# Reload of the node features and the layer-normed activations moved into the attention output stage

A Trainium2 kernel in raw Bass, reviewed for correctness before it was run.

## The reference

~~~python
import numpy as np
import jax
import jax.numpy as jnp
def _softmax(x, axis=-1):
    return jax.nn.softmax(x, axis=axis)
def _gelu(x):
    return jax.nn.gelu(x, approximate=True)
def _silu(x):
    return jax.nn.silu(x)
def _sigmoid(x):
    return jax.nn.sigmoid(x)
def _layernorm(x, axis=-1, eps=1e-05):
    m = jnp.mean(x, axis=axis, keepdims=True)
    v = jnp.var(x, axis=axis, keepdims=True)
    return (x - m) / jnp.sqrt(v + eps)
def _scatter_add(tgt, idx, src, axis=0):
    return tgt.at[idx].add(src)
def _segment_sum(src, seg, n):
    return jax.ops.segment_sum(src, seg, n)
kernel_name = 'mk_gnn_preln_d2_gnn_r8_0f2cad'
def setup_inputs(seed: int=0):
    np.random.seed(seed)
    _w = jnp.asarray
    def _rec_inputs():
        import jax
        import jax.numpy as jnp
        _gk = jax.random.key(seed)
        x = -0.000202 + 1 * jax.random.normal(jax.random.fold_in(_gk, 1), (12500, 64), jnp.float32)
        _s = jax.random.randint(jax.random.fold_in(_gk, 2), (200000,), 0, 12500, jnp.int32)
        _d = jax.random.randint(jax.random.fold_in(_gk, 3), (200000,), 0, 12500, jnp.int32)
        _loop = jnp.arange(12500, dtype=jnp.int32)
        src = jnp.concatenate([_s, _d, _loop])
        dst = jnp.concatenate([_d, _s, _loop])
        _o = jnp.argsort(dst, stable=True)
        src = src[_o]
        dst = dst[_o]
        edge_attr_64 = -6.74381e-05 + 0.999835 * jax.random.normal(jax.random.fold_in(_gk, 12), (412500, 64), jnp.float32)
        edge_type_10 = jax.random.randint(jax.random.fold_in(_gk, 14), (412500,), 0, 10, jnp.int32)
        edge_type_8 = jax.random.randint(jax.random.fold_in(_gk, 15), (412500,), 0, 8, jnp.int32)
        return (x, src, dst, edge_attr_64, edge_type_10, edge_type_8)
    x, src, dst, edge_attr_64, edge_type_10, edge_type_8 = _rec_inputs()
    def _L0_gnn_setup():
        import jax, jax.numpy as jnp
        import numpy as np
        NEG_SLOPE = 0.01
        N_NODES = 12500
        N_EDGES = 156250
        N_REL = 10
        D = 64
        key = jax.random.key(seed)
        ks = jax.random.split(key, 8)
        return {'nfeat': jax.random.normal(ks[0], (N_NODES, D), dtype=jnp.float32), 'efeat': jax.random.normal(ks[1], (N_EDGES, D), dtype=jnp.float32), 'relation_weight': jax.random.normal(ks[2], (N_REL, D, D), dtype=jnp.float32) * (1.0 / np.sqrt(D)), 'res_fc_w': jax.random.normal(ks[3], (D, D), dtype=jnp.float32) * (1.0 / np.sqrt(D)), 'res_fc2_w': jax.random.normal(ks[4], (D, D), dtype=jnp.float32) * (1.0 / np.sqrt(D)), 'src': jax.random.randint(ks[5], (N_EDGES,), 0, N_NODES, dtype=jnp.int32), 'dst': jnp.sort(jax.random.randint(ks[6], (N_EDGES,), 0, N_NODES, dtype=jnp.int32)), 'etype': jax.random.randint(ks[7], (N_EDGES,), 0, N_REL, dtype=jnp.int32)}
    _L0_gnn_all = _L0_gnn_setup()
    _L0_gnn_in = {k: v for k, v in _L0_gnn_all.items() if k in ('relation_weight', 'res_fc_w', 'res_fc2_w')}
    del _L0_gnn_all
    def _L1_gnn_setup():
        import jax, jax.numpy as jnp
        import numpy as np
        N_NODES = 6250
        N_EDGES = 200000
        D = 64
        R = 8
        def _rgcn_layer(x, edge_index, edge_type, W, root, bias):
            src, dst = (edge_index[0], edge_index[1])
            h = jnp.einsum('nd,rdf->rnf', x, W)
            msg = h[edge_type, src]
            agg = jax.ops.segment_sum(msg, dst, num_segments=x.shape[0])
            return agg + x @ root + bias
        key = jax.random.key(seed)
        ks = jax.random.split(key, 9)
        adj = jax.random.randint(ks[0], (2, N_EDGES), 0, N_NODES, dtype=jnp.int32)
        features = jax.random.normal(ks[1], (N_NODES, D), dtype=jnp.float32)
        edge_type = jax.random.randint(ks[2], (N_EDGES,), 0, R, dtype=jnp.int32)
        s = 1.0 / np.sqrt(D)
        W1 = jax.random.normal(ks[3], (R, D, D), dtype=jnp.float32) * s
        root1 = jax.random.normal(ks[4], (D, D), dtype=jnp.float32) * s
        b1 = jnp.zeros((D,), dtype=jnp.float32)
        W2 = jax.random.normal(ks[5], (R, D, D), dtype=jnp.float32) * s
        root2 = jax.random.normal(ks[6], (D, D), dtype=jnp.float32) * s
        b2 = jnp.zeros((D,), dtype=jnp.float32)
        return {'adj': adj, 'features': features, 'edge_type': edge_type, 'W1': W1, 'root1': root1, 'b1': b1, 'W2': W2, 'root2': root2, 'b2': b2}
    _L1_gnn_all = _L1_gnn_setup()
    _L1_gnn_in = {k: v for k, v in _L1_gnn_all.items() if k in ('W1', 'root1', 'b1', 'W2', 'root2', 'b2')}
    del _L1_gnn_all
    return {'x': x, 'src': src, 'dst': dst, 'edge_attr_64': edge_attr_64, 'edge_type_10': edge_type_10, 'edge_type_8': edge_type_8, 'L0_gnn_relation_weight': _L0_gnn_in['relation_weight'], 'L0_gnn_res_fc_w': _L0_gnn_in['res_fc_w'], 'L0_gnn_res_fc2_w': _L0_gnn_in['res_fc2_w'], 'L1_gnn_W1': _L1_gnn_in['W1'], 'L1_gnn_root1': _L1_gnn_in['root1'], 'L1_gnn_b1': _L1_gnn_in['b1'], 'L1_gnn_W2': _L1_gnn_in['W2'], 'L1_gnn_root2': _L1_gnn_in['root2'], 'L1_gnn_b2': _L1_gnn_in['b2']}
def reference(x, src, dst, edge_attr_64, edge_type_10, edge_type_8, L0_gnn_relation_weight, L0_gnn_res_fc_w, L0_gnn_res_fc2_w, L1_gnn_W1, L1_gnn_root1, L1_gnn_b1, L1_gnn_W2, L1_gnn_root2, L1_gnn_b2):
    import jax
    import jax.numpy as jnp
    def _L0_gnn_ref(nfeat, efeat, relation_weight, res_fc_w, res_fc2_w, src, dst, etype):
        import jax, jax.numpy as jnp
        import numpy as np
        NEG_SLOPE = 0.01
        N_NODES = 12500
        N_EDGES = 156250
        N_REL = 10
        D = 64
        n = nfeat.shape[0]
        proj = jnp.einsum('ni,rio->nro', nfeat, relation_weight)
        t_r = proj[src, etype]
        h_r = proj[dst, etype]
        att = jnp.sum(t_r * jnp.tanh(h_r + efeat), axis=-1)
        seg_max = jax.ops.segment_max(att, dst, num_segments=n)
        ex = jnp.exp(att - seg_max[dst])
        seg_sum = jax.ops.segment_sum(ex, dst, num_segments=n)
        a = ex / seg_sum[dst]
        h_nb = jax.ops.segment_sum(nfeat[src] * a[:, None], dst, num_segments=n)
        out = jax.nn.leaky_relu((nfeat + h_nb) @ res_fc_w.T, NEG_SLOPE) + jax.nn.leaky_relu(nfeat * h_nb @ res_fc2_w.T, NEG_SLOPE)
        return out
    def _L1_gnn_ref(adj, features, edge_type, W1, root1, b1, W2, root2, b2):
        import jax, jax.numpy as jnp
        import numpy as np
        N_NODES = 6250
        N_EDGES = 200000
        D = 64
        R = 8
        def _rgcn_layer(x, edge_index, edge_type, W, root, bias):
            src, dst = (edge_index[0], edge_index[1])
            h = jnp.einsum('nd,rdf->rnf', x, W)
            msg = h[edge_type, src]
            agg = jax.ops.segment_sum(msg, dst, num_segments=x.shape[0])
            return agg + x @ root + bias
        x = _rgcn_layer(features, adj, edge_type, W1, root1, b1)
        x = jax.nn.relu(x)
        x = _rgcn_layer(x, adj, edge_type, W2, root2, b2)
        return x
    edge_index = jnp.stack([src, dst])
    h = jnp.maximum(_layernorm(x, axis=-1), 0.0)
    x = x + _L0_gnn_ref(h, edge_attr_64, L0_gnn_relation_weight, L0_gnn_res_fc_w, L0_gnn_res_fc2_w, src, dst, edge_type_10)
    h = jnp.maximum(_layernorm(x, axis=-1), 0.0)
    x = x + _L1_gnn_ref(edge_index, h, edge_type_8, L1_gnn_W1, L1_gnn_root1, L1_gnn_b1, L1_gnn_W2, L1_gnn_root2, L1_gnn_b2)
    return x
_drawn_inputs = setup_inputs
def setup_inputs(seed=0):
    import zlib
    import numpy as np
    out = dict(_drawn_inputs(seed))
    spreads = {'L1_gnn_b1': (0.0, 0.661), 'L1_gnn_b2': (0.0, 2.0)}
    factors = {}
    for name, (base, spread) in spreads.items():
        noise = np.random.default_rng([zlib.crc32(name.encode()), seed]).standard_normal(out[name].shape)
        drawn = base * np.exp(spread * noise) if base else spread * noise
        out[name] = jnp.asarray(drawn.astype(out[name].dtype))
    for name, factor in factors.items():
        out[name] = (out[name] * factor).astype(out[name].dtype)
    return out
~~~

## The kernel before

This version passed the check below.

Parts that the change does not touch are left out, as marked.

~~~python
from contextlib import ExitStack
import concourse.bass as bass
from concourse import mybir
F32 = mybir.dt.float32
I32 = mybir.dt.int32
BF16 = mybir.dt.bfloat16
ALU = mybir.AluOpType
ACT = mybir.ActivationFunctionType
AX = mybir.AxisListType
RMAX = bass.bass_isa.ReduceOp.max
P = 128
D = 64
GT = 4
BT = 8
BE = BT * P
W = 64
SLOTS = 4
NEG_MASK = -1e30
NEG_START = -1e28
TINY = 1e-30
LN_EPS = 1e-5
LEAK = 0.01
# ... lines 23 to 118 left out
def edge_indices(nc, sem, sh, m, local, engines, src, dst, type0, type1):
    NG = -(-sh.NB // P)
# ... lines 121 to 131 left out
    def sb(name, shape, dt):
        return local.enter_context(nc.sbuf_tensor(name, shape, dt))
# ... lines 134 to 142 left out
    ps = [local.enter_context(nc.psum_tensor(f"ps_turn{n}", [P, 4, P], F32)) for n in range(2)]
    def take(eng, copy, g, t):
        n = rows_of[g]
        eng.wait_ge(turned, BT * g + t + 1)
        rows_i = turned_rows[g % 2]
        if g >= 2:
# ... lines 149 to 200 left out
    def index(g):
        n, q = rows_of[g], g % 2
        dve.wait_ge(loaded[q], sum(loads_of[q:g + 1:2]))
        if g >= 2:
            dve.wait_ge(turned, BT * (g - 1))
            dve.wait_ge(stored[q], 80 * (g // 2))
        r_src, r_dst, r_t0, r_t1 = (t[0:n, :] for t in raws[q])
# ... lines 208 to 264 left out
    def tensor_piece(g):
# ... lines 266 to 272 left out
        for t in range(BT):
# ... lines 274 to 276 left out
            for a in range(4):
                last = nc.tensor.transpose(ps[t % 2][:, a, 0:n], vals[g % 2][0:n, a, t * P:(t + 1) * P],
                                           m.ident[0:n, 0:n])
            last.then_inc(turned, 1)
    work.before = {"sync": sync_before, "vector": vector_before}
    work.piece = {"sync": sync_piece, "vector": vector_piece, "scalar": scalar_piece, "gpsimd": gpsimd_piece,
                  "tensor": tensor_piece}
    work.after = {"sync": sync_after, "vector": vector_after, "gpsimd": gpsimd_after}
    return work
def load_nodes(eng, sh, dst, dram, loaded):
    whole = sh.N // P
    eng.dma_start(dst[:, 0:whole, :], dram[0:whole * P, :].rearrange("(t p) d -> p t d", p=P)).then_inc(loaded, 16)
    eng.dma_start(dst[0:sh.N - whole * P, whole, :], dram[whole * P:sh.N, :]).then_inc(loaded, 16)
def layernorm_relu(nc, sem, sh, name, h, x, scratch, x_dram=None):
    made, root = sem(f"{name}_made"), sem(f"{name}_root")
    cleared, loaded = (sem(f"{name}_{x}") if x_dram is not None else None for x in ("cleared", "loaded"))
    with ExitStack() as local:
        def sb(what):
            return local.enter_context(nc.sbuf_tensor(f"{name}_{what}", [P, sh.NT], F32))
        mean, var, std, rstd = sb("mean"), sb("var"), sb("std"), sb("rstd")
        wide = [P, sh.NT, D]
        with nc.Block() as block:
            @block.sync
            def _(sp):
                if x_dram is not None:
                    sp.wait_ge(cleared, 1)
                    load_nodes(sp, sh, x, x_dram, loaded)
            @block.vector
            def _(dve):
                v = nc.vector
                if x_dram is not None:
                    v.memset(x[:, sh.N // P:sh.NT, :], 0.0).then_inc(cleared, 1)
                    dve.wait_ge(loaded, 32)
                v.tensor_reduce(mean[:, :], x[:, :, :], AX.X, ALU.add).then_inc(made, 1)
# ... lines 311 to 329 left out
def relation_table(nc, sem, sh, m, name, table, weights, n_rel, h=None, with_h=False, root=None, bias=None,
                   beside=None, h_dram=None):
    wide = (2 * D) if with_h else D
    off = wide - D
    per_bank = n_rel // 2 if n_rel * D > 512 else n_rel
    banks = n_rel // per_bank
    w_in, w_split, tops_ready, rest_ready, mid_ready, low_ready, projected, rows_ready = (
        sem(f"{name}_{x}") for x in ("weights", "w_split", "tops", "rest", "mid", "low", "projected", "rows"))
    staged, turned = (sem(f"{name}_{x}") if h is not None else None for x in ("staged", "turned"))
    rooted, sums_ready = (sem(f"{name}_{x}") if root is not None else None for x in ("rooted", "sums"))
    copies_ready = sem(f"{name}_copies") if with_h else None
    stored = [sem(f"{name}_stored{q}") for q in range(2)]
    h_kept = sem(f"{name}_h_kept") if h_dram is not None else None
    beside = beside or Beside(0)
    n_mat = n_rel + (root is not None)
    with ExitStack() as local:
        def sb(what, shape, dt=F32):
            return local.enter_context(nc.sbuf_tensor(f"{name}_{what}", shape, dt))
        def psum(what, lanes, n):
            return [local.enter_context(nc.psum_tensor(f"{name}_{what}{q}", [lanes, 512], F32)) for q in range(n)]
# ... lines 350 to 357 left out
        ps_w = [psum(f"ps_w{u}", P, banks) for u in range(2)]
        ps_r = psum("ps_r", D, 2) if root is not None else None
        def columns(g):
            return bass.ds(g.number * (GT * P), GT * P)
        with nc.Block() as block:
            @block.sync
            def _(sp):
                for half in range(2):
                    lanes = slice(half * D, half * D + D)
                    sp.dma_start(w[lanes, 0:n_rel, :], weights.rearrange("r i o -> i r o")).then_inc(w_in, 16)
                    if root is not None:
                        sp.dma_start(w[lanes, n_rel, :], root).then_inc(w_in, 16)
                if root is not None:
                    sp.dma_start(b_root[:, :], bias.rearrange("(o a) -> o a", a=1)).then_inc(w_in, 16)
                def step(g):
                    g = g.back(1)
                    if not g.exists():
                        return
                    sp.wait_ge(rows_ready, g.count() * GT)
                    if with_h:
                        sp.wait_ge(copies_ready, g.count())
                    sp.dma_start(table[columns(g), :, :].rearrange("(t p) r d -> p t (r d)", p=P),
                                 rows[:, g.slot, :, :, :].rearrange("p t r d -> p t (r d)")
                                 ).then_inc(stored[g.slot], 16)
                beside.start("sync")
                if h_dram is not None:
                    sp.dma_start(h_dram.rearrange("(t p) d -> p t d", p=P), h[:, :, :]).then_inc(h_kept, 16)
                each_group(sp, sh, step, drain=1, **beside.within("sync"))
                sp.wait_ge(stored[0], 16 * ((sh.NG + 1) // 2))
                sp.wait_ge(stored[1], 16 * (sh.NG // 2))
                if h_dram is not None:
                    sp.wait_ge(h_kept, 16)
                beside.end("sync")
            if h is not None:
                @block.gpsimd
                def _(pool):
                    each_group(pool, sh, lambda g: stage_group(
                        nc, pool, sh, m, g, h_tile, h[:, bass.ds(g.number * GT, GT), :], staged, turned),
                        **beside.within("gpsimd"))
                    beside.end("gpsimd")
            @block.tensor
            def _(pe):
                def turn(g):
                    if g.back(2).exists():
                        pe.wait_ge(rest_ready, g.back(2).count())
                    pe.wait_ge(staged, g.count())
                    hold(pe, m)
                    for u in range(GT):
                        last = nc.tensor.transpose(ps_t[g.slot][:, u * P:(u + 1) * P], h_tile[:, g.slot, u, :],
                                                   m.ident[:, :])
                    last.then_inc(turned, 1)
                def project(g):
                    pe.wait_ge(low_ready, g.count())
                    terms = ((h12, w11), (h12, w22), (h13, w31))
                    if root is not None:
                        if g.back(2).exists():
                            pe.wait_ge(sums_ready, g.back(2).count())
# ... lines 415 to 429 left out
                def step(g):
                    if h is not None and g.exists(sh.NG):
                        turn(g)
                    if g.back(1).exists():
# ... lines 434 to 437 left out
            def _(act):
                if root is not None:
                    act.wait_ge(w_in, 16 * 5)
                def split_tops(g):
                    if g.back(2).exists():
                        act.wait_ge(projected, g.back(2).count() * GT)
                    if h is not None:
                        act.wait_ge(turned, g.count())
                        for parts in (h12, h13):
                            nc.scalar.copy(parts[0:D, g.slot, :], ps_t[g.slot][:, :]).then_inc(tops_ready, 1)
# ... lines 448 to 467 left out
                def step(g):
# ... lines 469 to 471 left out
                    if with_h and g.back(1).exists():
                        copy_h(g.back(1))
                    if root is not None and g.back(1).exists():
                        start_sums(g.back(1))
                each_group(act, sh, step, drain=1, peeled=2, **beside.within("scalar"))
            @block.vector
            def _(dve):
                v = nc.vector
                def split_weights():
                    dve.wait_ge(w_in, 16 * (2 if root is None else 5))
                    v.tensor_copy(w11[:, :, :], w[:, :, :]).then_inc(w_split, 1)
                    dve.wait_ge(w_split, 1)
# ... lines 484 to 490 left out
                def split_rest(g):
                    if g.back(2).exists():
                        dve.wait_ge(low_ready, g.back(2).count())
                    dve.wait_ge(tops_ready, g.count() * 2)
                    if h is not None:
                        v.tensor_tensor(h_rest[D:P, g.slot, :], ps_t[g.slot][:, :], h12[0:D, g.slot, :],
                                        ALU.subtract).then_inc(rest_ready, 1)
# ... lines 498 to 524 left out
                split_weights()
                beside.start("vector")
                each_group(dve, sh, step, drain=1, peeled=2, **beside.within("vector"))
                beside.end("vector")
def hold(eng, m):
    eng.sem_inc(m.held)
def stage_group(nc, pool, sh, m, t, slots, source, staged, used):
    if t.back(2).exists():
        pool.wait_ge(used, t.back(2).count())
        hold(pool, m)
    nc.gpsimd.tensor_copy(slots[:, t.slot, :, :], source).then_inc(staged, 1)
def passes_of(eng, m):
    span = eng.value_load(m.span_i[0:1, 0:1], min_val=0, max_val=m.max_span)
    return eng.snap(span // W + 1)
def near_or_far(eng, m, program):
    place = eng.value_load(m.span_i[0:1, 1:2], min_val=0, max_val=m.max_place)
    with eng.If(place < P):
        program(True)
    with eng.Else():
        program(False)
def next_windows(nc, dve, sh, m, moved, j):
    nc.vector.tensor_scalar(m.base_f[:, :], m.base_f[:, :], float(W), float(sh.N), ALU.add, ALU.min
                            ).then_inc(moved, 1)
    nc.vector.tensor_scalar(m.base_i[:, :], m.base_i[:, :], W, sh.N, ALU.add, ALU.min).then_inc(moved, 1)
    dve.wait_ge(moved, (j + 1) * 2)
def first_windows(nc, sem, m, name):
    spread = sem(f"{name}_windows")
    with nc.Block() as block:
        @block.sync
        def _(sp):
            sp.dma_start(m.base_f[:, :], m.base_f_dram.rearrange("b a -> (b a)").partition_broadcast(P)
# ... lines 556 to 558 left out
def attention_edges(nc, sem, sh, m, table, edge_attr):
# ... lines 560 to 570 left out
    with ExitStack() as local:
        def sb(name, shape, dt=F32):
            return local.enter_context(nc.sbuf_tensor(name, shape, dt))
        def psum(name):
            return [local.enter_context(nc.psum_tensor(f"{name}{q}", [P, 512], F32)) for q in range(2)]
# ... lines 576 to 590 left out
        ps_turn, ps_spread = (local.enter_context(nc.psum_tensor(n, [P, 512], F32)) for n in ("ps_turn", "ps_spread"))
        ps_place = local.enter_context(nc.psum_tensor("ps_place", [P, BE], F32))
        ps_sum, ps_dst = psum("ps_sum"), psum("ps_dst")
        tiles = [P, BT, W]
        with nc.Block() as block:
            @block.sync
            def _(sp):
                def program(near_by):
                    def step(b):
                        if not b.first_use():
                            sp.wait_ge(masked_ready, b.back(SLOTS).count())
                        sp.dma_start(rows[:, b.slot, :, :].rearrange("p a t -> p (a t)"),
# ... lines 603 to 622 left out
            def _(pool):
                pool.wait_ge(cleared, 3)
                def program(near_by):
                    def step(b):
                        if not b.first_use():
                            pool.wait_ge(summed, b.back(SLOTS).count())
                        pool.wait_ge(loaded[b.slot], b.slot_count(32))
                        hold(pool, m)
                        if b.is_masked(sh):
                            return
                        if not near_by:
                            for t in range(BT):
                                nc.gpsimd.indirect_dma_start(
# ... lines 636 to 645 left out
                near_or_far(pool, m, program)
            @block.vector
            def _(dve):
                v = nc.vector
                v.memset(from_src[:, :, :, 0:D], 1.0).then_inc(cleared, 1)
                v.memset(run_max[:, :], NEG_START).then_inc(cleared, 1)
# ... lines 652 to 663 left out
                def scores(b):
# ... lines 665 to 669 left out
                    dve.wait_ge(tanh_ready, b.count())
                    if not b.is_masked(sh):
                        dve.wait_ge(src_in[b.slot], b.gathers(sh, 16 * BT))
                    e = edge[:, b.slot, :, :]
# ... lines 674 to 719 left out
                def before_tanh_far(b):
                    e = edge[:, b.slot, :, :]
                    dve.wait_ge(loaded[b.slot], b.slot_count(32))
                    if not b.is_masked(sh):
                        dve.wait_ge(dst_in[b.slot], b.gathers(sh, 16 * BT))
                    v.tensor_tensor(e, e, from_dst[:, b.slot, :, D:2 * D], ALU.add).then_inc(pre_ready, 1)
# ... lines 726 to 773 left out
                    hold(pe, m)
                    nc.tensor.transpose(ps_turn[0:W, 0:P], lane_max[:, b.slot, :], m.ident[:, :]
                                        ).then_inc(max_turned, 1)
                def sum_block(b):
                    pe.wait_ge(weight_ready, b.count())
                    if b.back(2).exists():
                        pe.wait_ge(added, b.back(2).count())
                    for t in range(BT):
                        last = nc.tensor.matmul(ps_sum[b.bank][:, 0:W], from_src[:, b.slot, t, 0:2 * D],
                                                wgt[:, b.slot, t, :], start=(t == 0), stop=(t == BT - 1))
                    last.then_inc(summed, 1)
                def pick_dst(b):
                    pe.wait_ge(picked, b.count())
                    if b.back(2).exists():
                        pe.wait_ge(pre_ready, b.back(2).count())
                    for t in range(BT):
                        last = nc.tensor.matmul(ps_dst[b.bank][:, t * D:(t + 1) * D],
                                                pick[:, b.bank, t * P:(t + 1) * P], near[:, b.slot, t, :],
                                                start=True, stop=True)
                    last.then_inc(dst_ready, 1)
                def program(near_by):
                    stages = [(turn_maxima, 2), (sum_block, 3), (spread_maxima, 2)]
                    if near_by:
                        stages = [stages[0], (spread_places, 0), *stages[1:], (pick_dst, 0)]
                    def step(b):
                        for stage, lag in stages:
                            if b.back(lag).exists(sh.NB):
                                stage(b.back(lag))
                    each_block(pe, sh, passes_of(pe, m), step, drain=3, peeled=2)
                near_or_far(pe, m, program)
def attention_output(nc, sem, sh, m, x, h, fc1, fc2):
    (w_zero, w_in, w_turned, w_ready, staged, turned, den_ready, inv_ready, nb_ready, pair_ready, pair_turned, pair_copied,
     mixed, leak_ready, kept, half_ready, x_ready) = (sem("out0_" + x) for x in (
         "w_zero", "w_in", "w_turned", "w_ready", "staged", "turned", "den", "inv", "nb", "pair", "pair_turned",
         "pair_copied", "mixed", "leak", "kept", "half", "x"))
    with ExitStack() as local:
        def sb(name, shape):
            return local.enter_context(nc.sbuf_tensor(name, shape, F32))
        def psum(name):
            return [local.enter_context(nc.psum_tensor(f"{name}{q}", [P, 512], F32)) for q in range(2)]
        w_raw, w = sb("fc_raw", [P, P]), sb("fc", [P, P])
        den, inv = sb("den", [P, 2, GT]), sb("inv", [P, 2, GT])
        nb = sb("nb", [P, 2, GT, D])
        sums_tile = sb("sums_tile", [P, 2, GT, P])
        pair, pair_t = sb("pair", [P, 2, GT, 2 * D]), sb("pair_t", [P, 2, GT * P])
        leak = sb("leak", [P, 2, GT, 2 * D])
        ps_n, ps_p, ps_m = psum("ps_nodes"), psum("ps_pair"), psum("ps_mixed")
        with nc.Block() as block:
            @block.sync
            def _(sp):
                sp.wait_ge(w_zero, 1)
                sp.dma_start(w_raw[0:D, 0:D], fc1).then_inc(w_in, 16)
                sp.dma_start(w_raw[D:P, D:P], fc2).then_inc(w_in, 16)
            @block.gpsimd
            def _(pool):
                each_group(pool, sh, lambda g: stage_group(
                    nc, pool, sh, m, g, sums_tile,
                    m.sums[:, bass.ds(g.number * (GT * P), GT * P)].rearrange("f (t p) -> f t p", p=P), staged, turned))
            @block.tensor
            def _(pe):
                pe.wait_ge(w_in, 32)
                nc.tensor.transpose(ps_m[0][:, 0:P], w_raw[:, :], m.ident[:, :]).then_inc(w_turned, 1)
                pe.wait_ge(w_ready, 1)
                def turn_sums(g):
                    if g.back(2).exists():
                        pe.wait_ge(nb_ready, g.back(2).count())
                    pe.wait_ge(staged, g.count())
                    for u in range(GT):
                        last = nc.tensor.transpose(ps_n[g.slot][:, u * P:(u + 1) * P], sums_tile[:, g.slot, u, :],
                                                   m.ident[:, :])
                    last.then_inc(turned, 1)
                def turn_pairs(g):
                    pe.wait_ge(pair_ready, g.count() * 2)
                    if g.back(2).exists():
                        pe.wait_ge(pair_copied, g.back(2).count())
                    for u in range(GT):
                        last = nc.tensor.transpose(ps_p[g.slot][:, u * P:(u + 1) * P], pair[:, g.slot, u, :],
                                                   m.ident[:, :])
                    last.then_inc(pair_turned, 1)
                def mix(g):
                    pe.wait_ge(pair_copied, g.count())
                    if g.back(2).exists():
                        pe.wait_ge(half_ready, g.back(2).count())
                    for u in range(GT):
                        last = nc.tensor.matmul(ps_m[g.slot][:, u * P:(u + 1) * P],
                                                pair_t[:, g.slot, u * P:(u + 1) * P], w[:, :], start=True, stop=True)
                    last.then_inc(mixed, 1)
                def step(g):
                    for stage, lag in ((turn_sums, 0), (turn_pairs, 1), (mix, 2)):
                        if g.back(lag).exists(sh.NG):
                            stage(g.back(lag))
                each_group(pe, sh, step, drain=2, peeled=2)
            @block.scalar
            def _(act):
                act.wait_ge(w_turned, 1)
                nc.scalar.copy(w[:, :], ps_m[0][:, 0:P]).then_inc(w_ready, 1)
                def copy_pairs(g):
                    act.wait_ge(pair_turned, g.count())
                    if g.back(2).exists():
                        act.wait_ge(mixed, g.back(2).count())
                    nc.scalar.copy(pair_t[:, g.slot, :], ps_p[g.slot][:, :]).then_inc(pair_copied, 1)
                def leaks(g):
                    act.wait_ge(mixed, g.count())
                    if g.back(2).exists():
                        act.wait_ge(kept, g.back(2).count())
                    nc.scalar.mul(leak[:, g.slot, :, :].rearrange("p t d -> p (t d)"), ps_m[g.slot][:, :], LEAK
                                  ).then_inc(leak_ready, 1)
                def step(g):
                    for stage, lag in ((copy_pairs, 1), (leaks, 2)):
                        if g.back(lag).exists(sh.NG):
                            stage(g.back(lag))
                each_group(act, sh, step, drain=2, peeled=2)
            @block.vector
            def _(dve):
                v = nc.vector
                v.memset(w_raw[:, :], 0.0).then_inc(w_zero, 1)
                def neighbours(g):
                    q = g.slot
                    hh = h[:, bass.ds(g.number * GT, GT), :]
                    sums = ps_n[q][:, :].rearrange("p (t f) -> p t f", t=GT)
                    dve.wait_ge(turned, g.count())
                    v.tensor_scalar(den[:, q, :], sums[:, :, 0], TINY, None, ALU.max).then_inc(den_ready, 1)
                    dve.wait_ge(den_ready, g.count())
                    v.reciprocal(inv[:, q, :], den[:, q, :]).then_inc(inv_ready, 1)
                    dve.wait_ge(inv_ready, g.count())
                    v.tensor_tensor(nb[:, q, :, :], sums[:, :, D:2 * D],
                                    inv[:, q, :].unsqueeze(2).to_broadcast([P, GT, D]), ALU.mult).then_inc(nb_ready, 1)
                    dve.wait_ge(nb_ready, g.count())
                    if g.back(2).exists():
                        dve.wait_ge(pair_turned, g.back(2).count())
                    v.tensor_tensor(pair[:, q, :, 0:D], hh, nb[:, q, :, :], ALU.add).then_inc(pair_ready, 1)
                    v.tensor_tensor(pair[:, q, :, D:2 * D], hh, nb[:, q, :, :], ALU.mult).then_inc(pair_ready, 1)
                def residual(g):
                    q = g.slot
                    xx = x[:, bass.ds(g.number * GT, GT), :]
                    dve.wait_ge(leak_ready, g.count())
                    v.tensor_tensor(leak[:, q, :, :], leak[:, q, :, :], ps_m[q][:, :].rearrange(
                        "p (t f) -> p t f", t=GT), ALU.max).then_inc(half_ready, 1)
                    dve.wait_ge(half_ready, g.count())
                    v.tensor_tensor(xx, xx, leak[:, q, :, 0:D], ALU.add).then_inc(x_ready, 1)
                    dve.wait_ge(x_ready, g.count())
                    v.tensor_tensor(xx, xx, leak[:, q, :, D:2 * D], ALU.add).then_inc(kept, 1)
                def step(g):
                    for stage, lag in ((neighbours, 0), (residual, 2)):
                        if g.back(lag).exists(sh.NG):
                            stage(g.back(lag))
                each_group(dve, sh, step, drain=2, peeled=2)
                dve.wait_ge(kept, sh.NG)
def relation_edges(nc, sem, sh, m, name, table):
    loaded = [sem(f"{name}_loaded{q}") for q in range(SLOTS)]
    src_in = [sem(f"{name}_src_in{q}") for q in range(SLOTS)]
    alike_ready, summed, added, moved = (sem(f"{name}_{x}") for x in (
        "alike", "summed", "added", "moved"))
    flat_table = table.rearrange("n r d -> (n r) d")
    with ExitStack() as local:
        def sb(what, shape, dt=F32):
            return local.enter_context(nc.sbuf_tensor(f"{name}_{what}", shape, dt))
        rows = sb("rows", [P, SLOTS, 4, BT], I32)
        msg = sb("msg", [P, SLOTS, BT, D])
        alike = sb("alike", [P, SLOTS, BT, W])
        ps_sum = [local.enter_context(nc.psum_tensor(f"{name}_ps{q}", [D, 512], F32)) for q in range(2)]
        tiles = [P, BT, W]
        with nc.Block() as block:
            @block.sync
            def _(sp):
                def step(b):
                    if not b.first_use():
                        sp.wait_ge(summed, b.back(SLOTS).count())
                    sp.dma_start(rows[:, b.slot, :, :].rearrange("p a t -> p (a t)"),
                                 m.rows_dram[bass.ds(b.number, 1), :, :].rearrange("b p c -> p (b c)")
                                 ).then_inc(loaded[b.slot], 16)
                each_block(sp, sh, passes_of(sp, m), step, at_end=lambda j: sp.wait_ge(summed, (j + 1) * sh.NB))
            @block.gpsimd
            def _(pool):
                def step(b):
                    if not b.first_use():
                        pool.wait_ge(summed, b.back(SLOTS).count())
                    pool.wait_ge(loaded[b.slot], b.slot_count(16))
# ... lines 952 to 959 left out
                each_block(pool, sh, passes_of(pool, m), step,
                           at_end=lambda j: pool.wait_ge(summed, (j + 1) * sh.NB))
            @block.vector
            def _(dve):
                def one_hot(b):
                    dve.wait_ge(loaded[b.slot], b.slot_count(16))
                    nc.vector.scalar_tensor_tensor(
                        alike[:, b.slot, :, :], rows[:, b.slot, 3, :].bitcast(F32).unsqueeze(2).to_broadcast(tiles),
                        m.base_f[:, bass.ds(b.number, 1)], m.iota[:, :].unsqueeze(1).to_broadcast(tiles),
                        ALU.subtract, ALU.is_equal).then_inc(alike_ready, 1)
                def add_sums(b):
# ... lines 971 to 974 left out
                    dve.wait_ge(summed, b.count())
                    nc.vector.tensor_tensor(part, part, ps_sum[b.bank][:, 0:W], ALU.add).then_inc(added, 1)
                def step(b):
                    if b.exists(sh.NB):
# ... lines 979 to 985 left out
            def _(pe):
                def step(b):
                    pe.wait_ge(alike_ready, b.count())
                    if not b.is_masked(sh):
                        pe.wait_ge(src_in[b.slot], b.gathers(sh, 16 * BT))
                    if b.back(2).exists():
# ... lines 992 to 997 left out
def output(nc, sem, sh, m, x, out):
    staged, turned, ready, stored = (sem("out_" + x) for x in ("staged", "turned", "ready", "stored"))
    whole = sh.N // (GT * P)
    with ExitStack() as local:
        sums_tile = local.enter_context(nc.sbuf_tensor("sums_tile_out", [D, 2, GT, P], F32))
        ps = [local.enter_context(nc.psum_tensor(f"out_ps{q}", [P, 512], F32)) for q in range(2)]
        with nc.Block() as block:
            @block.gpsimd
            def _(pool):
                each_group(pool, sh, lambda g: stage_group(
                    nc, pool, sh, m, g, sums_tile,
                    m.sums[0:D, bass.ds(g.number * (GT * P), GT * P)].rearrange("f (t p) -> f t p", p=P), staged, turned))
            @block.tensor
            def _(pe):
                def step(g):
                    if g.back(2).exists():
                        pe.wait_ge(ready, g.back(2).count())
                    pe.wait_ge(staged, g.count())
                    hold(pe, m)
                    for u in range(GT):
                        last = nc.tensor.transpose(ps[g.slot][:, u * D:(u + 1) * D], sums_tile[:, g.slot, u, :],
                                                   m.ident[0:D, 0:D])
                    last.then_inc(turned, 1)
                each_group(pe, sh, step)
            @block.vector
            def _(dve):
                def step(g):
                    dve.wait_ge(turned, g.count())
                    xx = x[:, bass.ds(g.number * GT, GT), :]
                    nc.vector.tensor_tensor(xx, xx, ps[g.slot][:, 0:GT * D].rearrange("p (t d) -> p t d", d=D),
                                            ALU.add).then_inc(ready, 1)
                each_group(dve, sh, step)
            @block.sync
            def _(sp):
                def step(g):
# ... lines 1033 to 1048 left out
def build(nc, x, src, dst, edge_attr, type0, type1, w_rel, fc1, fc2, w1, root1, b1, w2, root2, b2, out):
# ... lines 1050 to 1053 left out
    m.rows_dram = nc.dram_tensor("edge_rows", (sh.NB, P, 4 * BT), I32, kind="Internal").ap()
    m.near_dram = nc.dram_tensor("edge_near", (sh.NB, BE), BF16, kind="Internal").ap()
    m.near_base_dram = nc.dram_tensor("near_base_int", (sh.NB, BT), I32, kind="Internal").ap()
    m.base_i_dram = nc.dram_tensor("base_int", (sh.NB, 1), I32, kind="Internal").ap()
    m.base_f_dram = nc.dram_tensor("base_float", (sh.NB, 1), F32, kind="Internal").ap()
    table0 = nc.dram_tensor("table0", (sh.NPAD, sh.R0, 2 * D), F32, kind="Internal").ap()
    table1 = nc.dram_tensor("table1", (sh.NPAD, sh.R1, D), F32, kind="Internal").ap()
    h_dram = nc.dram_tensor("h0", (sh.NPAD, D), F32, kind="Internal").ap()
    with ExitStack() as ctx:
        def sem(name):
            return ctx.enter_context(nc.semaphore(name))
        def sb(name, shape, dt=F32):
            return ctx.enter_context(nc.sbuf_tensor(name, shape, dt))
        m.held = sem("held")
        m.ident, m.ones, m.iota = sb("ident", [P, P]), sb("ones", [P, P]), sb("iota", [P, W])
        m.lane, m.ones_bf = sb("lane", [P, 1]), sb("ones_bf", [1, P], BF16)
        m.base_i, m.base_f = sb("base_i", [1, sh.NB], I32), sb("base_f", [P, sh.NB])
        m.span_i = sb("span_i", [1, 2], I32)
        m.near_base = sb("near_base", [1, sh.NB * BT], I32)
        wide = [P, sh.NT, D]
        constants(nc, sem, m)
        with nc.sbuf_tensor("h_a", wide, F32) as h_a:
            with nc.sbuf_tensor("x_a", wide, F32) as x_a, nc.sbuf_tensor("sq_a", wide, F32) as sq_a:
                layernorm_relu(nc, sem, sh, "ln0", h_a, x_a, sq_a, x_dram=x)
            with ExitStack() as local:
                engines = (nc.sync, nc.vector, nc.scalar, nc.gpsimd, nc.tensor)
                indices = edge_indices(nc, sem, sh, m, local, engines, src, dst, type0, type1)
                relation_table(nc, sem, sh, m, "tab0", table0, w_rel, sh.R0, h=h_a, with_h=True, beside=indices,
                               h_dram=h_dram)
        m.sums = sb("sums", [P, sh.NWIN])
        attention_edges(nc, sem, sh, m, table0, edge_attr)
        x_b = sb("x_b", wide)
        with nc.sbuf_tensor("h_b", wide, F32) as h_b, nc.sbuf_tensor("sq_b", wide, F32) as sq_b:
            reloaded = sem("reloaded")
            x_clear = sem("x_clear")
            with nc.Block() as block:
                @block.vector
                def _(dve):
                    nc.vector.memset(x_b[:, sh.N // P:sh.NT, :], 0.0).then_inc(x_clear, 1)
                @block.sync
                def _(sp):
                    sp.dma_start(h_b[:, :, :], h_dram.rearrange("(t p) d -> p t d", p=P)).then_inc(reloaded, 16)
                    sp.wait_ge(x_clear, 1)
                    load_nodes(sp, sh, x_b, x, reloaded)
                    sp.wait_ge(reloaded, 48)
            attention_output(nc, sem, sh, m, x_b, h_b, fc1, fc2)
            layernorm_relu(nc, sem, sh, "ln1", h_b, x_b, sq_b)
            first_windows(nc, sem, m, "conv1")
            relation_table(nc, sem, sh, m, "tab1", table1, w1, sh.R1, h=h_b, root=root1, bias=b1)
        relation_edges(nc, sem, sh, m, "conv1", table1)
        first_windows(nc, sem, m, "conv2")
        relation_table(nc, sem, sh, m, "tab2", table1, w2, sh.R1, root=root2, bias=b2)
        relation_edges(nc, sem, sh, m, "conv2", table1)
        output(nc, sem, sh, m, x_b, out)
_INS = ["x", "src", "dst", "edge_attr_64", "edge_type_10", "edge_type_8", "L0_gnn_relation_weight",
        "L0_gnn_res_fc_w", "L0_gnn_res_fc2_w", "L1_gnn_W1", "L1_gnn_root1", "L1_gnn_b1", "L1_gnn_W2",
        "L1_gnn_root2", "L1_gnn_b2"]
def kernel(**inputs):
    import numpy as _np
    import concourse.bacc as _bacc
    from concourse import mybir as _mybir
    from concourse.bass_utils import run_bass_kernel_spmd as _run
    nc = _bacc.Bacc("TRN2", target_bir_lowering=False, num_devices=1)
    arrays, args = {}, []
    for name in _INS:
        a = _np.ascontiguousarray(inputs[name])
        arrays[f"in_{name}"] = a
        args.append(nc.dram_tensor(f"in_{name}", a.shape, _mybir.dt.from_np(a.dtype), kind="ExternalInput").ap())
    out = nc.dram_tensor("out_0", inputs["x"].shape, _mybir.dt.float32, kind="ExternalOutput").ap()
    build(nc, *args, out)
    r = _run(nc, [arrays], core_ids=[0])
    return r.results[0]["out_0"]
~~~

## The change

Reading x and the saved h back from DRAM used to take a block of its own, which ended before the attention output stage began. The change issues those DMAs from the sync queue of the attention output block, behind the two small weight loads. The weight transpose, the staging of the sums and the first PE transposes can then run while the reload is in flight. The vector engine waits for h before its first group and for x before its first residual, each on its own semaphore.

~~~diff
--- before.py
+++ after.py
@@ -800,12 +800,13 @@
                             if b.back(lag).exists(sh.NB):
                                 stage(b.back(lag))
                     each_block(pe, sh, passes_of(pe, m), step, drain=3, peeled=2)
                 near_or_far(pe, m, program)
-def attention_output(nc, sem, sh, m, x, h, fc1, fc2):
-    (w_zero, w_in, w_turned, w_ready, staged, turned, den_ready, inv_ready, nb_ready, pair_ready, pair_turned, pair_copied,
+def attention_output(nc, sem, sh, m, x, h, x_dram, h_dram, fc1, fc2):
+    h_loaded, x_loaded = sem("h_reloaded"), sem("x_reloaded")
+    (zeroed, w_in, w_turned, w_ready, staged, turned, den_ready, inv_ready, nb_ready, pair_ready, pair_turned, pair_copied,
      mixed, leak_ready, kept, half_ready, x_ready) = (sem("out0_" + x) for x in (
-         "w_zero", "w_in", "w_turned", "w_ready", "staged", "turned", "den", "inv", "nb", "pair", "pair_turned",
+         "zeroed", "w_in", "w_turned", "w_ready", "staged", "turned", "den", "inv", "nb", "pair", "pair_turned",
          "pair_copied", "mixed", "leak", "kept", "half", "x"))
     with ExitStack() as local:
         def sb(name, shape):
             return local.enter_context(nc.sbuf_tensor(name, shape, F32))
@@ -820,11 +821,13 @@
         ps_n, ps_p, ps_m = psum("ps_nodes"), psum("ps_pair"), psum("ps_mixed")
         with nc.Block() as block:
             @block.sync
             def _(sp):
-                sp.wait_ge(w_zero, 1)
+                sp.wait_ge(zeroed, 2)
                 sp.dma_start(w_raw[0:D, 0:D], fc1).then_inc(w_in, 16)
                 sp.dma_start(w_raw[D:P, D:P], fc2).then_inc(w_in, 16)
+                sp.dma_start(h[:, :, :], h_dram.rearrange("(t p) d -> p t d", p=P)).then_inc(h_loaded, 16)
+                load_nodes(sp, sh, x, x_dram, x_loaded)
             @block.gpsimd
             def _(pool):
                 each_group(pool, sh, lambda g: stage_group(
                     nc, pool, sh, m, g, sums_tile,
@@ -885,9 +888,10 @@
                 each_group(act, sh, step, drain=2, peeled=2)
             @block.vector
             def _(dve):
                 v = nc.vector
-                v.memset(w_raw[:, :], 0.0).then_inc(w_zero, 1)
+                v.memset(w_raw[:, :], 0.0).then_inc(zeroed, 1)
+                v.memset(x[:, sh.N // P:sh.NT, :], 0.0).then_inc(zeroed, 1)
                 def neighbours(g):
                     q = g.slot
                     hh = h[:, bass.ds(g.number * GT, GT), :]
                     sums = ps_n[q][:, :].rearrange("p (t f) -> p t f", t=GT)
@@ -904,8 +908,10 @@
                     v.tensor_tensor(pair[:, q, :, 0:D], hh, nb[:, q, :, :], ALU.add).then_inc(pair_ready, 1)
                     v.tensor_tensor(pair[:, q, :, D:2 * D], hh, nb[:, q, :, :], ALU.mult).then_inc(pair_ready, 1)
                 def residual(g):
                     q = g.slot
+                    if not g.back(1).exists():
+                        dve.wait_ge(x_loaded, 32)
                     xx = x[:, bass.ds(g.number * GT, GT), :]
                     dve.wait_ge(leak_ready, g.count())
                     v.tensor_tensor(leak[:, q, :, :], leak[:, q, :, :], ps_m[q][:, :].rearrange(
                         "p (t f) -> p t f", t=GT), ALU.max).then_inc(half_ready, 1)
@@ -916,8 +922,9 @@
                 def step(g):
                     for stage, lag in ((neighbours, 0), (residual, 2)):
                         if g.back(lag).exists(sh.NG):
                             stage(g.back(lag))
+                dve.wait_ge(h_loaded, 16)
                 each_group(dve, sh, step, drain=2, peeled=2)
                 dve.wait_ge(kept, sh.NG)
 def relation_edges(nc, sem, sh, m, name, table):
     loaded = [sem(f"{name}_loaded{q}") for q in range(SLOTS)]
@@ -1083,21 +1090,9 @@
         m.sums = sb("sums", [P, sh.NWIN])
         attention_edges(nc, sem, sh, m, table0, edge_attr)
         x_b = sb("x_b", wide)
         with nc.sbuf_tensor("h_b", wide, F32) as h_b, nc.sbuf_tensor("sq_b", wide, F32) as sq_b:
-            reloaded = sem("reloaded")
-            x_clear = sem("x_clear")
-            with nc.Block() as block:
-                @block.vector
-                def _(dve):
-                    nc.vector.memset(x_b[:, sh.N // P:sh.NT, :], 0.0).then_inc(x_clear, 1)
-                @block.sync
-                def _(sp):
-                    sp.dma_start(h_b[:, :, :], h_dram.rearrange("(t p) d -> p t d", p=P)).then_inc(reloaded, 16)
-                    sp.wait_ge(x_clear, 1)
-                    load_nodes(sp, sh, x_b, x, reloaded)
-                    sp.wait_ge(reloaded, 48)
-            attention_output(nc, sem, sh, m, x_b, h_b, fc1, fc2)
+            attention_output(nc, sem, sh, m, x_b, h_b, x, h_dram, fc1, fc2)
             layernorm_relu(nc, sem, sh, "ln1", h_b, x_b, sq_b)
             first_windows(nc, sem, m, "conv1")
             relation_table(nc, sem, sh, m, "tab1", table1, w1, sh.R1, h=h_b, root=root1, bias=b1)
         relation_edges(nc, sem, sh, m, "conv1", table1)
~~~

## The check

The check is the build for the chip, then a run in the instruction-level simulator with its race detector on. The run must end, and the outputs must be finite and agree with the reference within bounds. The ways it can end:

A. it passes
B. a data race: two accesses to the same memory (SBUF, PSUM or DRAM) that nothing orders, a PSUM bank conflict among them
C. a semaphore race: a wait that different increments can meet, or an increment or clear that is not ordered with a wait and can change what the wait sees
D. deadlock or hang: instructions wait on each other for ever, whether the build finds the cycle, the simulator stops, or the run times out
E. NaN or inf turns up in an output or on the way
F. wrong values: finite, but they differ from the reference by more than the check allows
G. a read of memory that was never written or still holds another tile's data, or an access out of bounds
H. the build refuses the kernel: no space, an operand or instruction that the hardware rules do not allow, or a check of the builder such as low-precision accumulation
I. the chip stops the program with an error

## The review, before the run

The main risk is an access to `h` or `x` that the removed block used to order.

**h.** One DMA writes it, `.then_inc(h_loaded, 16)`. In this block only `neighbours` reads it, on DVE. `dve.wait_ge(h_loaded, 16)` stands ahead of `each_group`, so every trip is covered. The source `h_dram` was complete before `tab0` ended, by `sp.wait_ge(h_kept, 16)`. Safe.

**x, loaded part.** `load_nodes` issues two DMAs of 16 each, and the wait is for 32, the full sum. With N = 12500 they write tiles 0 to 96 and 84 rows of tile 97. After the loads, only `residual` touches `x` in this block.

**x, tail.** DVE zeroes tiles 97 to 99, and the second DMA overwrites 84 rows of tile 97. `sp.wait_ge(zeroed, 2)` needs both memsets, so the write-after-write is ordered. The zero rows that DVE later reads are ordered by memset → `zeroed` → SP → DMA → `x_loaded` → DVE. `layernorm_relu` uses the same chain with `cleared` and `loaded`, and it passed.

**The conditional wait.** This is the place that deserves the least trust: `if not g.back(1).exists(): dve.wait_ge(x_loaded, 32)`. It must fire for residual group 0, which runs at step 2 because of the lag. If step 2 lay inside a rolled loop where `exists()` is always true, the wait would vanish and `x` would race.

The body of `each_group` is not shown, but its uses pin down the meaning. `stage_group` and `output` test `back(2)` with the default peel. `leaks` tests `back(2)` at lag 2, four steps back, with `peeled=2`. That fits a peel counted in rounds of two slots, so steps 0 to 3 are traced exactly.

Step 2 then gives group 0 with back(1) = -1, and the wait is emitted. Step 3 gives group 1, where it is not needed, since DVE is in order. Rolled steps start at 4, where back(3) is at least 1. If `exists()` were false in the loop, the wait would only repeat on a semaphore that stays at 32.

**Semaphores.** `zeroed` gets two increments from one engine and is waited at 2. `w_in` still gets 32 for the PE wait. `h_loaded` and `x_loaded` are separate, so completions of one load cannot satisfy the other's wait. Two semaphores go and two come, so the total is unchanged.

**Deadlock.** DVE issues both memsets before it waits. SP needs only those memsets and then issues all four DMAs. PE needs `w_in`, ACT needs `w_turned`, and Pool starts freely. No cycle.

**The removed barrier.** Pool now reads `m.sums` in the first block after `attention_edges`. The last sums are added on DVE. `next_windows` ends with `dve.wait_ge(moved, (j + 1) * 2)`, on later DVE instructions, which should retire the adds before the block closes. That call site in `attention_edges` is not shown. The final `relation_edges` followed directly by `output` has the same adjacency and passed.

New writes into SBUF and PSUM freed by `attention_edges` rely on that same block end. The old reload block wrote `h_b` and `x_b` under it too.

**End of block.** SP no longer waits for its loads, but DVE waits on both and finishes with `dve.wait_ge(kept, sh.NG)`. No load is in flight when `ln1` starts.

**Space and shapes.** The same tensors are allocated in the same order. The DMA patterns are unchanged. The call passes `x, h_dram` in the order of the new signature, and the generator's `x` does not shadow the parameter.

**PSUM.** `ps_m[0]` holds the turned weights until `w_ready`, before `mix` reuses it, as before.

**Numerics.** The arithmetic is the same on the same values.

Chances: A 91%, B 4%, C 1%, D 1%, E 0.5%, F 0.5%, G 1%, H 1%, I 0%.

Forecast: A.

## The result

The version passed the check.

## Why

The old code loaded `x` and `h` in a block of their own and waited there with `sp.wait_ge(reloaded, 48)`, so that block's end ordered the loads ahead of every later use. The pass means that the detector found no access which the new semaphores and the remaining block ends leave unordered.

**`h`.** One DMA writes it with `.then_inc(h_loaded, 16)`. Only `neighbours` reads it in this block, and `dve.wait_ge(h_loaded, 16)` stands before `each_group`, so it covers every trip. Inside `step` and tied to a later group it would have come too late for group 0. The DRAM source was finished in `tab0`, where SP waits with `sp.wait_ge(h_kept, 16)` before the block ends.

**`x`, the two DMAs.** `load_nodes` adds 16 twice to `x_loaded`, and the wait is for 32, the whole sum. A wait for 16 could be met by a mixture of parts of both DMAs. The Trainium skill's page "DMA: Bandwidth & Descriptors" describes this hazard for DMAs in flight that share a semaphore. Likewise, one shared semaphore for `h` and `x` would have let the `x` loads help to meet the wait for `h`. Neither slip was run.

**`x`, the tail.** 12500 // 128 is 97, and 12500 − 97·128 is 84. The memset clears from tile 97 onwards, and the second DMA then writes 84 rows of tile 97. `sp.wait_ge(zeroed, 2)` makes SP wait for both memsets. Left at 1, it would have been met by the memset of `w_raw` alone, and the clear of `x` would have been unordered with the DMA into tile 97. That was not run.

**The conditional wait.** `if not g.back(1).exists():` must put the wait into the trace before the first `residual`, which is group 0 at step 2 because of the lag of 2. Nothing else in the block waits on `x_loaded`. Had step 2 been part of a rolled body in which the test is false, DVE would have read and written `x` with nothing ordering it after the DMAs, and the detector was on. The pass therefore decides that the wait is there. Once it is met, later groups are covered, since DVE runs in order and the semaphore only rises.

**Deadlock.** In code order DVE issues both memsets, then waits for `h_loaded`. SP waits only for those memsets before it issues all five DMAs: two for the weights, one for `h` and two for `x`. PE waits for `w_in`, which still reaches 32 from the two weight DMAs. Had `dve.wait_ge(h_loaded, 16)` been placed above the memsets, DVE would have waited for SP and SP for DVE. That was not run.

**The removed block.** Pool's staging now reads `m.sums` in the block right after `attention_edges`, and the loads write memory allocated after that function returns. The end of the `attention_edges` block has to order both. The passing version already had that adjacency, with `relation_edges` followed by `output`, and the pass confirms it here.

**The other end.** SP leaves without waiting for its loads. DVE waits on both and closes with `dve.wait_ge(kept, sh.NG)`, so `ln1` finds `x` and `h` settled.

The evidence does not settle how many steps `peeled=2` traces separately, since the body of `each_group` is left out. It also does not settle whether the wait is emitted once or more often, nor whether the reload now overlaps enough to save time.

## On a chip

No chip run is shown. The waits ask for the full DMA increments, 16 for `h` and 32 for the two loads of `x`, which the skill's DMA page gives as the condition for all data to have landed. How DMA and engine timing fall out on a chip, and any gain from the overlap, stay open.

## The review in hindsight

The forecast was right. The deciding step was to pick out `if not g.back(1).exists(): dve.wait_ge(x_loaded, 32)` as the weakest place and ask whether step 2 is traced separately or lies in a rolled body. The counts for `zeroed`, `h_loaded` and `x_loaded` and the look at the removed barrier closed the rest.

One argument is weaker than it reads. The review says the existing guards, such as `leaks` testing `back(2)` at lag 2, "pin down the meaning" of `peeled=2`. They agree with a peel in rounds of two slots but do not prove it. If a guard were taken as true too early, it might give only a wait for a count of zero, which would do no harm and so leave no trace in a passing run. Better support is that `g.slot` indexes Python lists such as `ps_n[g.slot]`, so a rolled body has to keep the slot fixed and a unit of two steps is natural. The body of `each_group` is left out, so only the pass shows that the wait comes before the first `residual`, and the number of peeled steps stays open. The review also counts four DMAs on SP where there are five, which does not change its argument about deadlock.

## What to carry to other kernels

When a load moves out of a block of its own into the block that uses it, list everything the old block's end ordered: readers of the loaded data, writers of the same bytes such as clears, and the work before and after. Give loads that are in flight together and have separate waits separate semaphores, and where several DMAs in flight share one, wait for the full sum. A wait emitted only for the first group must be checked against where the loop stops being traced step by step, counting in the stage's lag.
